# A change to a kernel

A Trainium2 kernel in raw Bass. Each change is traced through the code before it is run; then its result is given, and at the end why.

## The inputs

From the reference program:

~~~python
kernel_name = 'mk_metaformer_d2_conv_nchw256_r4_a414dd'
~~~

The reference program's inputs, by name, type and shape:

~~~text
x: float32 [8, 64, 16, 16]
L0_conv_w_off: float32 [27, 64, 3, 3]
L0_conv_b_off: float32 [27]
L0_conv_w: float32 [64, 64, 3, 3]
L0_conv_b: float32 [64]
L0_conv_gamma: float32 [64]
L0_conv_beta: float32 [64]
L0_conv_run_mean: float32 [64]
L0_conv_run_var: float32 [64]
L0_ffn_U_i: float32 [64, 64]
L0_ffn_V_i: float32 [64, 64]
L0_ffn_b_i: float32 [64]
L0_ffn_U_f: float32 [64, 64]
L0_ffn_V_f: float32 [64, 64]
L0_ffn_b_f: float32 [64]
L0_ffn_U_c: float32 [64, 64]
L0_ffn_V_c: float32 [64, 64]
L0_ffn_b_c: float32 [64]
L0_ffn_U_o: float32 [64, 64]
L0_ffn_V_o: float32 [64, 64]
L0_ffn_b_o: float32 [64]
L1_conv_offset_w: float32 [27, 64, 3, 3]
L1_conv_offset_b: float32 [27]
L1_conv_dcn_w: float32 [64, 64, 3, 3]
L1_ffn_router_w: float32 [8, 64]
L1_ffn_w1: float32 [8, 682, 64]
L1_ffn_w2: float32 [8, 64, 682]
L1_ffn_w3: float32 [8, 682, 64]
~~~

## The kernel

This version passes the check below. Parts that the changes do not touch are left out, as marked.

~~~python
from contextlib import ExitStack
import concourse.bass as bass
from concourse import mybir
F32 = mybir.dt.float32
F16 = mybir.dt.float16
I32 = mybir.dt.int32
ALU = mybir.AluOpType
ACT = mybir.ActivationFunctionType
AX = mybir.AxisListType
B, C, H, W = 8, 64, 16, 16
T = H * W
BQ = B // 2
COLS = BQ * T
P = 2 * C
TAPS = 9
OFF = 3 * TAPS
PW = W + 2
PADN = PW * PW
NP = 6
KG = 3
MATS = 2 * TAPS * 2
TG = 4
NG = MATS // TG
LAG = 4
NEXT = LAG - 1
TL = 5
RING = 3
SR = 6
SSCALE = 1024.0
ZTOP = 8
STEPS = H * W
CHUNK = 256
E = 8
HID = 682
FT = HID // 128
REST = HID % 128
PAIRS = E // 2
PT = 2 * FT + 1
PH = PT * 128
# ... lines 40 to 42 left out
PAIRK = 2 * PH // CHUNK + W2B * C // CHUNK
MAX0 = 4
POWER = MAX0 + W13K + W2K
SPLIT = (POWER + 16, POWER + 30 + 2 * PAIRK)
MLAG = 3
MR = 4
KTOP = 14
XSCALE = 256.0
ZSCALE = 2.0 ** (ZTOP - KTOP) / XSCALE
WTOP = 14
HSCALE = 2.0 ** 15 / (2 * C) ** 2
NCH = 4
CH = B * T // NCH
JJ = CH // 128
def build(nc, x, consts, conv_w, conv_b, sample_w, bn, lstm_u, lstm_v, lstm_b, router, w13, w2, out):
    with ExitStack() as ctx:
        def sb(name, shape, dt=F32):
            return ctx.enter_context(nc.sbuf_tensor(name, shape, dt))
        def sem(name):
            return ctx.enter_context(nc.semaphore(name))
        bank = [ctx.enter_context(nc.psum_tensor(f"bank{i}", [P, 512], F32)) for i in range(8)]
        tent_c = sb("tent_c", [P, 2, 2, TAPS, 16])
        ident = sb("ident", [P, P])
        mean_w = sb("mean_w", [P, P])
        rank_c = sb("rank_c", [P, E])
# ... lines 68 to 82 left out
        dist = sb("dist", [P, 2, 2 * TAPS, 16])
        far = sb("far", [P, 2, 2 * TAPS, 16])
        tent = [sb(f"tent{p}", [P, 2, 2 * TAPS, 16]) for p in range(2)]
        tentx = [sb(f"tentx{p}", [P, 2, TAPS, 16]) for p in range(2)]
        st = [sb(f"st{p}", [P, 2, TAPS, 256]) for p in range(2)]
        spare = sb("spare", [P, 640])
        shi = sb("shi", [P, SR, TG, 128], F16)
        zw = [sb(f"zw{p}", [P, 2, TAPS, 2, C], F16) for p in range(2)]
        osb = sb("osb", [P, 2, 2, 2, C])
        cmax = sb("cmax", [P, 2])
        cpow = sb("cpow", [1, 3, 2])
        csc = sb("csc", [P, 2, 2])
        ores = sb("ores", [P, T])
        lu = sb("lu", [P, 2, 192])
        lv = sb("lv", [C, 192])
        lb = sb("lb", [1, 192])
        ones = sb("ones", [1, 128])
        hr = sb("hr", [C, 2 * W, B])
        scan_io = sb("scan_io", [C, 2 * B * 3 + 8])
        cell = bank[7][0:C, 0:B * 3].rearrange("p (b k) -> p b k", k=3)
        scan_add = scan_io[:, 0:24]
        scan_mul = scan_io[:, 26:50]
        scan_one = scan_io[:, 0:52].rearrange("p (a n) -> p a n", a=2)[:, :, 0:24] \
            .rearrange("p a (b k) -> p a b k", k=3)[:, :, :, 1]
        scan_ig = scan_io[:, 0:56].rearrange("p (a n) -> p a n", a=2)[:, :, 0:24] \
            .rearrange("p a (b k) -> p a b k", k=3)[:, :, :, 0]
        scan_hc = scan_add.rearrange("p (b k) -> p b k", k=3)[:, :, 2]
        tcell = sb("tcell", [C, B])
        tog = sb("tog", [C, B])
        hup = sb("hup", [P, 2, BQ, W])
        rw = sb("rw", [P, 2 * E])
        wmax = sb("wmax", [P, 2])
        wpart = sb("wpart", [P, W13K + W2K])
        wpow = sb("wpow", [1, 3, 2])
        wsc = sb("wsc", [P, 8])
        w13s = sb("w13s", [P, PAIRS, 2 * PH])
        wh = [sb(f"wh{q}", [P, 2 * PH], F16) for q in range(2)]
        wl = [sb(f"wl{q}", [P, 2 * PH], F16) for q in range(2)]
        w2f = sb("w2f", [P, PAIRS, W2B, C])
        w2p = [sb(f"w2p{q}", [P, W2B, 2, C], F16) for q in range(2)]
        hid = sb("hid", [P, MR, 512])
        def over(t, at, shape, dt=F32):
            n = 1
            for size in shape[1:]:
                n *= size
            flat = t.rearrange("p a b c -> p (a b c)")
            if dt == F16:
                return flat[:, at:at + n // 2].bitcast(F16)
            return flat[:, at:at + n]
# ... lines 132 to 147 left out
        def place(p, g):
            return (NG * p + g) % SR
        S = {}
        def s(name):
            if name not in S:
                S[name] = sem(name)
            return S[name]
        for l in range(2):
            for n in ("pads", "flat", "taps", "conv_done", "om_sb", "omt_ps", "omt_sb", "z_ps", "z_act",
                      "z_dve", "sig", "tent", "st_ready", "tr_done", "s_high", "s_low", "sz_done",
                      "dist", "far", "tents", "osb", "out_ps", "out_sb", "res"):
                s(f"c{l}_{n}")
        for l in range(4):
            for n in ("mean", "xc", "sq", "var", "sd", "rs", "rb", "rt", "xn"):
                s(f"n{l}_{n}")
        for n in ("ld_const", "ld_mean", "ld_x", "ld_conv", "ld_lstm", "ld_w13", "ld_late", "ld_w2",
                  "zero", "bn_a", "bn_d",
                  "c_max", "c_tr", "c_pow", "c_bc", "c_scale",
                  "w_part", "w_max", "w_tr", "w_pow", "w_bc", "w_scale", "w_fac", "w_high", "w_split", "w_stored", "l_scaled",
                  "l_gi", "l_o", "l_act", "l_oact", "l_c", "l_tc", "l_h", "l_hc", "l_up", "l_res", "l_init",
                  "m_w0", "m_w1", "m_high", "m_scaled", "m_parts", "m_log", "m_max", "m_exp", "m_sm", "m_ge",
                  "m_h", "m_silu", "m_hid", "m_hh", "m_hl", "m_zero", "m_y", "m_acc", "m_sum", "m_tr",
                  "m_out", "st_out"):
            s(n)
        def pixels(t, p0, p1, b4):
            return t[p0:p1, bass.ts(b4, T)]
        block = ctx.enter_context(nc.Block())
        @block.sync
        def _(sp):
            for hf in range(2):
                sp.dma_start(xs[hf * C:hf * C + C, :].rearrange("c (b t) -> c b t", b=BQ), x[hf])\
                    .then_inc(s("ld_x"), 16)
            sp.dma_start(convw[0][:, :, :, :], conv_w[0]).then_inc(s("ld_conv"), 16)
            sp.dma_start(convb[:, :], conv_b).then_inc(s("ld_conv"), 16)
            sp.dma_start(samw[0][:, :], sample_w[0]).then_inc(s("ld_conv"), 16)
            sp.dma_start(bnp[:, :], bn).then_inc(s("ld_conv"), 16)
            sp.dma_start(rank_c[:, :], consts[:, 2 * P:2 * P + E]).then_inc(s("ld_const"), 16)
            sp.dma_start(tent_c[:, :, :, :, :].rearrange("p a b c d -> p (a b c d)"),
# ... lines 186 to 197 left out
            def parts(q):
                kept = w13s[:, 2 + q, :].bitcast(F16).rearrange("p (k n) -> p k n", k=2)
                kept2 = w2f[:, 2 + q, :, :].rearrange("p a c -> p (a c)").bitcast(F16)
                used2 = w2p[q][:, :, :, :].rearrange("p a k c -> p (a k c)")
                return ((kept[:, 0, :], wh[q][:, :]), (kept[:, 1, :], wl[q][:, :]), (kept2, used2))
            for q in range(2):
                sp.wait_ge(s("w_split"), q + 1)
                for kept, used in parts(q):
                    sp.dma_start(kept, used).then_inc(s("w_stored"), 16)
            for q in range(2):
                sp.wait_ge(s("w_stored"), 96)
                sp.wait_ge(s("m_h"), 2 * NCH * PT * (q + 1))
                sp.wait_ge(s("m_y"), NCH * (q + 1))
                for kept, used in parts(q):
                    sp.dma_start(used, kept).then_inc(s(f"m_w{q}"), 16)
            for q in range(2):
                sp.wait_ge(s("m_out"), q + 1)
# ... lines 215 to 218 left out
            sp.wait_ge(s("st_out"), 64)
        @block.tensor
        def _(pe):
            def norm(l, ready, middle=None, end=None):
                for wait_sem, v in ready:
                    pe.wait_ge(s(wait_sem), v)
                for j in range(2):
                    nc.tensor.matmul(bank[j][:, :], mean_w[:, :], xs[:, j * 512:j * 512 + 512],
                                     start=True, stop=True).then_inc(s(f"n{l}_mean"), 1)
                for j in range(8):
                    if j % 4 == 0:
                        pe.wait_ge(s(f"n{l}_sq"), j // 4 + 1)
                    mm = nc.tensor.matmul(bank[2][:, 2 * j:2 * j + 2], sq[:, j * 128:j * 128 + 128],
                                          mean_w[:, 0:P:C], start=(j == 0), stop=True, skip_group_check=True)
                mm.then_inc(s(f"n{l}_var"), 1)
                if middle:
                    middle()
                pe.wait_ge(s(f"n{l}_rb"), 1)
                for j in range(8):
                    mm = nc.tensor.transpose(bank[j // 4][:, j % 4 * 128:j % 4 * 128 + 128],
                                             sq[:, j * 128:j * 128 + 128], ident[:, :])
                    if j % 4 == 3:
                        mm.then_inc(s(f"n{l}_rt"), 1)
                if end:
                    end()
            def conv(l):
                c = f"c{l}_"
                def offsets(m, half):
# ... lines 247 to 252 left out
                    for j in range(half * NP // 2, (half + 1) * NP // 2):
                        ky, kx = j // 2, 2 * (j % 2)
                        mm = nc.tensor.matmul(bank[0][0:OFF, 0:T], convw[l][:, p, j, :],
                                              img[:, ky:ky + H, kx:kx + W], start=(j == 0), stop=(j == NP - 1))
                    if half == 1:
                        mm.then_inc(s(c + "conv_done"), 1)
                def turn_offsets(m):
                    pe.wait_ge(s(c + "om_sb"), m + 1)
                    for t in range(2):
                        mm = nc.tensor.transpose(bank[0][:, 256 + t * OFF:256 + (t + 1) * OFF],
                                                 om[:, t * 128:t * 128 + 128], ident[0:OFF, 0:OFF])
                    mm.then_inc(s(c + "omt_ps"), 1)
                def taps(m, half):
                    p = m % 2
                    pe.wait_ge(s(c + "flat"), 2 * m + 2)
                    if m + half > 0:
                        pe.wait_ge(s(c + "z_dve"), 4 * m + 2 * half)
                    src = flat[p][:, half * 128:half * 128 + 128]
                    for j, k0, k1 in ((0, 0, TL), (1, TL, TAPS)):
                        for part in range(2):
                            mm = nc.tensor.matmul(bank[1 + j][:, 0:(k1 - k0) * C], src,
                                                  samp[l][:, part, k0 * C:k1 * C],
                                                  start=(part == 0), stop=(part == 1))
                        mm.then_inc(s(c + "z_ps"), 1)
                def turn_weights(m, g):
                    last = TG * g + TG - 1
                    pe.wait_ge(s(c + "st_ready"), 6 * m + last // (2 * KG) + 1)
                    if NG * m + g >= RING:
                        pe.wait_ge(s(c + "s_low"), NG * m + g - RING + 1)
                    for k in range(TG):
                        t, tap, half = (TG * g + k) // 18, (TG * g + k) % 18 // 2, k % 2
                        mm = nc.tensor.transpose(bank[3 + g % RING][:, k * 128:k * 128 + 128],
                                                 st[m % 2][:, t, tap, half * 128:half * 128 + 128], ident[:, :])
                    mm.then_inc(s(c + "tr_done"), 1)
                def sums(m, h):
# ... lines 288 to 293 left out
                    for k in range(TG):
# ... lines 295 to 297 left out
                        for part in (shi, slo):
                            mm = nc.tensor.matmul(bank[6][:, lo:lo + 2 * C], part[:, place(p, h), k, :],
                                                  zw[p][:, half, tap, :, :].rearrange("p k c -> p (k c)"),
                                                  start=(p == 0 and a == 0 and part is shi), stop=(a % 18 == 17),
                                                  skip_group_check=True)
                    mm.then_inc(s(c + "sz_done"), 1)
                def turn(i):
                    pe.wait_ge(s(c + "osb"), i + 1)
                    if i > 0:
                        pe.wait_ge(s(c + "out_sb"), i)
                    for t in range(2):
                        for k in range(2):
                            mm = nc.tensor.matmul(bank[7][:, t * 128:t * 128 + 128],
                                                  osb[:, t, k, :, :].rearrange("p h c -> p (h c)"), ident[:, :],
                                                  start=(t == 0 and k == 0), stop=(k == 1), skip_group_check=True)
                    mm.then_inc(s(c + "out_ps"), 1)
                offsets(0, 0)
# ... lines 315 to 344 left out
            def turn_max():
                pe.wait_ge(s("c_max"), 2)
                for k in range(2):
                    nc.tensor.transpose(bank[3][0:1, k * 128:k * 128 + 128], cmax[:, k:k + 1], ident[:, :])\
                        .then_inc(s("c_tr"), 1)
            def spread():
                pe.wait_ge(s("l_init"), 1)
                pe.wait_ge(s("c_pow"), 3)
                nc.tensor.matmul(bank[3][:, 256:258], ones[:, :], cpow[:, 2, :], start=True, stop=True)\
                    .then_inc(s("c_bc"), 1)
            norm(0, [("ld_x", 32)], turn_max, spread)
# ... lines 356 to 358 left out
            def gates_x(r, k):
# ... lines 360 to 363 left out
                if part == 0:
                    nc.tensor.matmul(bk[0:C, col:col + 128], lb[:, lo:lo + C], ones[:, :],
                                     start=(gate != 1), stop=False, skip_group_check=True)
                else:
                    hf = part - 1
                    rhs = xn[:, :].rearrange("p (b t) -> p b t", b=BQ)[:, :, r * W:r * W + W]
                    nc.tensor.matmul(bk[0:C, col + hf * C:col + hf * C + C], lu[:, hf, lo:lo + C], rhs,
                                     start=False, stop=False, skip_group_check=True)
            def biases():
                pe.wait_ge(s("ld_lstm"), 16 * 3)
                pe.wait_ge(s("l_init"), 3)
                pe.wait_ge(s("l_scaled"), 4)
                for gate in range(3):
                    gates_x(0, 3 * gate)
            norm(1, [("c0_res", BQ)], biases)
            pe.wait_ge(s("n1_xn"), 2)
            def largest_weights():
                pe.wait_ge(s("w_max"), 2)
                for k in range(2):
                    nc.tensor.transpose(bank[0][0:1, k * 128:k * 128 + 128], wmax[:, k:k + 1], ident[:, :])\
                        .then_inc(s("w_tr"), 1)
            def spread_scales():
                pe.wait_ge(s("w_pow"), 3)
                nc.tensor.matmul(bank[1][:, 0:2], ones[:, :], wpow[:, 2, :], start=True, stop=True)\
                    .then_inc(s("w_bc"), 1)
            for k in range(9):
                if k % 3 > 0:
                    gates_x(0, k)
            for n in range(STEPS):
                r, t = n // W, n % W
                pe.wait_ge(s("l_h"), n + 1)
                prev = hr[:, (n - 1) % (2 * W), :]
                both = bank[3 + r % 2][0:C, 0:256].rearrange("p (k b t) -> p k t b", k=2, t=W)
                go = bank[5 + r % 2][0:C, 0:128].rearrange("p (b t) -> p t b", t=W)[:, t, :]
                nc.tensor.matmul(both[:, 0, t, :], lv[:, C:2 * C], prev, start=False, stop=True,
                                 skip_group_check=True)
                nc.tensor.matmul(both[:, 1, t, :], lv[:, 0:C], prev, start=False, stop=True,
                                 skip_group_check=True).then_inc(s("l_gi"), 1)
                nc.tensor.matmul(go, lv[:, 2 * C:3 * C], prev, start=False, stop=True,
                                 skip_group_check=True).then_inc(s("l_o"), 1)
                if n == POWER + 2:
                    largest_weights()
# ... lines 406 to 409 left out
            pe.wait_ge(s("ld_late"), 32)
            norm(2, [("l_res", H)])
            pe.wait_ge(s("n2_xn"), 2)
            conv(1)
            norm(3, [("c1_res", BQ)])
            for j in range(8):
                if j % 4 == 0:
                    pe.wait_ge(s("n3_xn"), j // 4 + 1)
                mm = nc.tensor.matmul(bank[6][:, j * 16:j * 16 + 16], xn[:, j * 128:j * 128 + 128], rw[:, :],
                                      start=(j == 0), stop=True, skip_group_check=True)
            mm.then_inc(s("m_log"), 1)
            pe.wait_ge(s("m_parts"), 2)
            U = 2 * NCH * PT
            with pe.Fori(0, PAIRS // 2) as i:
                def first(u):
                    q, ch, k0 = u // (NCH * PT), u // PT % NCH, u % PT * 128
                    tok = slice(ch * CH, ch * CH + CH)
                    if u % (NCH * PT) == 0:
                        pe.wait_ge(s(f"m_w{q}"), 48 * i + 48)
                    pe.wait_ge(s("m_hid"), U * i + u + 1)
                    for k in range(2):
                        col = k * PH + k0
                        bk = bank[2 * k + u % 2]
                        nc.tensor.matmul(bk[:, :], wh[q][:, col:col + 128], xp[:, tok], start=True, stop=False)
                        nc.tensor.matmul(bk[:, :], wl[q][:, col:col + 128], xp[:, tok], start=False, stop=True)\
                            .then_inc(s("m_h"), 1)
                def second(u):
# ... lines 437 to 442 left out
                    for j in range(JJ):
                        lo = j % 2 * 4 * C + k * 2 * C
                        for part in (hh, hl):
                            mm = nc.tensor.matmul(bank[4 + 2 * (g % 2) + j // 2][:, lo:lo + n],
                                                  part[:, u % MR, j * 128:j * 128 + 128], rhs,
                                                  start=(t == 0 and j % 2 == 0 and part is hh),
                                                  stop=(t == PT - 1), skip_group_check=True)
                    if t == PT - 1:
                        mm.then_inc(s("m_y"), 1)
# ... lines 452 to 456 left out
            for j in range(8):
                if j % 4 == 0:
                    pe.wait_ge(s("m_sum"), j // 4 + 1)
                mm = nc.tensor.transpose(bank[6 + j // 4][:, j % 4 * 128:j % 4 * 128 + 128],
                                         sq[:, j * 128:j * 128 + 128], ident[:, :])
                if j % 4 == 3:
                    mm.then_inc(s("m_tr"), 1)
        @block.scalar
        def _(act):
            act.dma_start(mean_w[:, :], consts[:, 0:P]).then_inc(s("ld_mean"), 16)
            act.dma_start(ident[:, :], consts[:, P:2 * P]).then_inc(s("ld_mean"), 16)
            def norm(l, eps, following):
                nc.scalar.preload_act_table(ACT.Sqrt)
                for j in range(2):
                    col = slice(j * 512, j * 512 + 512)
                    act.wait_ge(s(f"n{l}_xc"), j + 1)
                    nc.scalar.activation(sq[:, col], xc[:, col], ACT.Square).then_inc(s(f"n{l}_sq"), 1)
                act.wait_ge(s(f"n{l}_var"), 1)
                nc.scalar.activation(dev[:, :], bank[2][:, 0:16], ACT.Sqrt, bias=epsc[:, eps:eps + 1])\
                    .then_inc(s(f"n{l}_sd"), 1)
                nc.scalar.preload_act_table(following)
            def conv(l):
                c = f"c{l}_"
                def pads(m):
                    p, b4 = m % 2, m // 2
                    own, other = C * p, C * (1 - p)
                    if m > 1:
                        act.wait_ge(s(c + "conv_done"), m - 1)
                    src = pixels(xn, own, own + C, b4).rearrange("c (y x) -> c y x", x=W)
                    for lo, x0 in ((own, 1), (other, 0)):
                        dst = pad[p][lo:lo + C, :].rearrange("c (y x) -> c y x", x=PW)
                        nc.scalar.copy(dst[:, 1:1 + H, x0:x0 + W], src).then_inc(s(c + "pads"), 1)
                def offsets(m):
                    act.wait_ge(s(c + "conv_done"), m + 1)
                    nc.scalar.activation(om[:, :], bank[0][0:OFF, 0:T], ACT.Identity,
                                         bias=convb[:, l:l + 1]).then_inc(s(c + "om_sb"), 1)
                def turned(m):
                    p = m % 2
                    if m > 1:
                        act.wait_ge(s(c + "tent"), m - 1)
                    act.wait_ge(s(c + "omt_ps"), m + 1)
                    nc.scalar.copy(omt[p][:, :, :].rearrange("p t k -> p (t k)"), bank[0][:, 256:256 + 2 * OFF])\
                        .then_inc(s(c + "omt_sb"), 1)
                    act.wait_ge(s(c + "omt_sb"), m + 1)
                    nc.scalar.activation(sig[p][:, :, :], omt[p][:, :, 2 * TAPS:OFF], ACT.Sigmoid)\
                        .then_inc(s(c + "sig"), 1)
                def tents(m):
                    act.wait_ge(s(c + "dist"), m + 1)
                    nc.scalar.activation(far[:, :, :, :], dist[:, :, :, :], ACT.Abs).then_inc(s(c + "far"), 1)
                    act.wait_ge(s(c + "far"), m + 1)
                    if m > 1:
                        act.wait_ge(s(c + "st_ready"), 6 * (m - 1))
                    nc.scalar.activation(tent[m % 2][:, :, :, :], far[:, :, :, :], ACT.Relu, scale=-1.0,
                                         bias=epsc[:, 2:3]).then_inc(s(c + "tents"), 1)
                def taps(m, half):
                    for j, k0, k1 in ((0, 0, TL), (1, TL, TAPS)):
                        act.wait_ge(s(c + "z_ps"), 4 * m + 2 * half + j + 1)
                        nc.scalar.activation(zw[m % 2][:, half, k0:k1, 0, :],
                                             bank[1 + j][:, 0:(k1 - k0) * C].rearrange("p (k c) -> p k c", c=C),
                                             ACT.Copy, scale=ZSCALE).then_inc(s(c + "z_act"), 1)
                def high(m, g):
                    act.wait_ge(s(c + "tr_done"), NG * m + g + 1)
                    if NG * m + g >= SR:
                        act.wait_ge(s(c + "sz_done"), NG * m + g - SR + 1)
                    nc.scalar.activation(shi[:, place(m % 2, g), :, :].rearrange("p k n -> p (k n)"),
                                         bank[3 + g % RING][:, :], ACT.Copy, scale=SSCALE)\
                        .then_inc(s(c + "s_high"), 1)
                def summed(i):
                    act.wait_ge(s(c + "sz_done"), NG * (2 * i + 2))
                    if i > 0:
                        act.wait_ge(s(c + "out_ps"), i)
                    for p in range(2):
                        ins = nc.scalar.copy(osb[:, :, :, p, :],
                                             bank[6][:, p * 256:p * 256 + 256]
                                             .rearrange("p (t k c) -> p t k c", t=2, k=2))
                    ins.then_inc(s(c + "osb"), 1)
                def result(i):
                    act.wait_ge(s(c + "out_ps"), i + 1)
                    if i > 0:
                        act.wait_ge(s(c + "res"), i)
                    if l == 0:
                        nc.scalar.activation(ores[:, :], bank[7][:, 0:T], ACT.Relu, scale=bnw[:, 0:1],
                                             bias=bnw[:, 4:5]).then_inc(s(c + "out_sb"), 1)
                    else:
                        nc.scalar.activation(ores[:, :], bank[7][:, 0:T], ACT.Copy, scale=csc[:, 1, 1:2])\
                            .then_inc(s(c + "out_sb"), 1)
# ... lines 543 to 584 left out
            conv(0)
            norm(1, 1, ACT.Tanh)
            def high_part(k):
                e, c = (2, 3, 0, 1)[k // PAIRK], k % PAIRK
                q = e % 2
                if k == 0:
                    act.wait_ge(s("w_scale"), 2)
                if k == 2 * PAIRK:
                    act.wait_ge(s("w_stored"), 96)
                if c < 2 * PH // CHUNK:
                    col = slice(c * CHUNK, c * CHUNK + CHUNK)
                    nc.scalar.activation(wh[q][:, col], w13s[:, e, col], ACT.Copy, scale=wsc[:, 0:1])\
                        .then_inc(s("w_high"), 1)
                else:
                    a = (c - 2 * PH // CHUNK) * (CHUNK // C)
                    row = slice(a, a + CHUNK // C)
                    nc.scalar.activation(w2p[q][:, row, 0, :], w2f[:, e, row, :], ACT.Copy, scale=wsc[:, 1:2])\
                        .then_inc(s("w_high"), 1)
            def lift(r, hf):
                if r >= 2:
                    act.wait_ge(s("l_res"), r - 1)
                nc.scalar.activation(hup[C * hf:C * hf + C, r % 2, :, :],
                                     hr[:, r % 2 * W:r % 2 * W + W, BQ * hf:BQ * hf + BQ].rearrange("p t b -> p b t"),
                                     ACT.Copy, scale=0.5).then_inc(s("l_up"), 1)
            act.wait_ge(s("l_init"), 3)
            for n in range(STEPS):
                r, t = n // W, n % W
                both = bank[3 + r % 2][0:C, 0:256].rearrange("p (k b t) -> p k t b", k=2, t=W)[:, :, t, :]
                go = bank[5 + r % 2][0:C, 0:128].rearrange("p (b t) -> p t b", t=W)[:, t, :]
                act.wait_ge(s("l_gi"), n + 1)
                nc.scalar.activation(scan_ig, both, ACT.Tanh).then_inc(s("l_act"), 1)
                act.wait_ge(s("l_o"), n + 1)
                nc.scalar.activation(tog[:, :], go, ACT.Tanh).then_inc(s("l_oact"), 1)
                act.wait_ge(s("l_c"), n + 1)
                nc.scalar.activation(tcell[:, :], cell[:, :, 2], ACT.Tanh, scale=0.5).then_inc(s("l_tc"), 1)
                if r > 0 and 1 <= t <= 2:
                    lift(r - 1, t - 1)
                for part in range(2):
                    if SPLIT[part] <= n < SPLIT[part] + 2 * PAIRK:
                        high_part(2 * PAIRK * part + n - SPLIT[part])
            act.wait_ge(s("l_h"), STEPS + 1)
            for hf in range(2):
                lift(H - 1, hf)
            norm(2, 0, ACT.Sigmoid)
            conv(1)
            norm(3, 1, ACT.Exp)
            act.wait_ge(s("n3_xn"), 2)
            for hf in range(2):
                nc.scalar.activation(xp[hf * C:hf * C + C, hf * COLS:hf * COLS + COLS],
# ... lines 634 to 639 left out
            U = 2 * NCH * PT
            with act.Fori(0, PAIRS // 2) as i:
                def high(u):
                    act.wait_ge(s("m_hid"), U * i + u + 3)
                    nc.scalar.copy(hh[:, u % MR, :], hid[:, u % MR, :]).then_inc(s("m_hh"), 1)
                for u in range(U):
                    act.wait_ge(s("m_h"), 2 * U * i + 2 * u + 1)
                    nc.scalar.activation(silu[:, u % 2, :], bank[u % 2][:, :], ACT.Silu, scale=wsc[:, 4:5])\
                        .then_inc(s("m_silu"), 1)
                    if u > 0:
# ... lines 650 to 652 left out
        def _(gp):
# ... lines 654 to 658 left out
            def conv(l):
                c = f"c{l}_"
                def outer(m):
                    p = m % 2
                    gp.wait_ge(s(c + "tents"), m + 1)
                    gp.wait_ge(s(c + "tent"), m + 1)
                    if m > 1:
                        gp.wait_ge(s(c + "tr_done"), NG * (m - 1))
                    for t in range(2):
                        for k in range(0, TAPS, KG):
                            ty = tent[p][:, t, k:k + KG, :].unsqueeze(3).broadcast_to([P, KG, 16, 16])
                            tx = tentx[p][:, t, k:k + KG, :].unsqueeze(2).broadcast_to([P, KG, 16, 16])
                            nc.gpsimd.tensor_tensor(
                                st[p][:, t, k:k + KG, :].rearrange("p k (y x) -> p k y x", x=16), ty, tx, ALU.mult)\
                                .then_inc(s(c + "st_ready"), 1)
                def add(i):
                    gp.wait_ge(s(c + "out_sb"), i + 1)
                    nc.gpsimd.tensor_tensor(pixels(xs, 0, P, i), pixels(xs, 0, P, i), ores[:, :], ALU.add)\
                        .then_inc(s(c + "res"), 1)
                for m in range(B):
                    outer(m)
                    if m % 2 == 1 and m > 1:
                        add((m - 3) // 2)
                add(BQ - 1)
            conv(0)
            gp.wait_ge(s("ld_lstm"), 48)
# ... lines 685 to 701 left out
            U = 2 * NCH * PT
# ... lines 703 to 708 left out
        def _(dve):
            def norm(l, first=None, second=None):
                for j in range(2):
                    col = slice(j * 512, j * 512 + 512)
                    dve.wait_ge(s(f"n{l}_mean"), j + 1)
                    nc.vector.tensor_tensor(xc[:, col], xs[:, col], bank[j][:, :], ALU.subtract)\
                        .then_inc(s(f"n{l}_xc"), 1)
                if first:
                    first()
                dve.wait_ge(s(f"n{l}_sd"), 1)
                nc.vector.reciprocal(dev[:, :], dev[:, :]).then_inc(s(f"n{l}_rs"), 1)
                dve.wait_ge(s(f"n{l}_rs"), 1)
                nc.vector.tensor_copy(sq[:, :].rearrange("p (k c) -> p k c", c=C),
                                      dev[:, :].unsqueeze(2).broadcast_to([P, 16, C])).then_inc(s(f"n{l}_rb"), 1)
                if second:
                    second()
                for j in range(2):
                    col = slice(j * 512, j * 512 + 512)
                    dve.wait_ge(s(f"n{l}_rt"), j + 1)
                    nc.vector.tensor_tensor(xn[:, col], xc[:, col], bank[j][:, :], ALU.mult)\
                        .then_inc(s(f"n{l}_xn"), 1)
            def conv(l):
# ... lines 731 to 743 left out
                def tap_images(m, half):
                    for j, k0, k1 in ((0, 0, TL), (1, TL, TAPS)):
                        dve.wait_ge(s(c + "z_act"), 4 * m + 2 * half + j + 1)
                        nc.vector.scalar_tensor_tensor(
                            out=zw[m % 2][:, half, k0:k1, 1, :],
                            in0=bank[1 + j][:, 0:(k1 - k0) * C].rearrange("p (k c) -> p k c", c=C),
                            scalar=ZSCALE, in1=zw[m % 2][:, half, k0:k1, 0, :],
                            op0=ALU.mult, op1=ALU.subtract).then_inc(s(c + "z_dve"), 1)
                def distances(m):
                    dve.wait_ge(s(c + "omt_sb"), m + 1)
                    if m > 0:
                        dve.wait_ge(s(c + "far"), m)
                    shift = omt[m % 2][:, :, 0:2 * TAPS].unsqueeze(3).broadcast_to([P, 2, 2 * TAPS, 16])
                    nc.vector.tensor_tensor(dist[:, :, :, :], tent_c[:, :, :, :, :].rearrange("p t a k n -> p t (a k) n"),
                                            shift, ALU.add).then_inc(s(c + "dist"), 1)
                def weighted(m):
                    p = m % 2
                    dve.wait_ge(s(c + "tents"), m + 1)
                    dve.wait_ge(s(c + "sig"), m + 1)
                    nc.vector.tensor_tensor(tentx[p][:, :, :, :], tent[p][:, :, TAPS:2 * TAPS, :],
                                            sig[p][:, :, :].unsqueeze(3).broadcast_to([P, 2, TAPS, 16]), ALU.mult)\
                        .then_inc(s(c + "tent"), 1)
                def low(m, g):
                    dve.wait_ge(s(c + "s_high"), NG * m + g + 1)
                    nc.vector.scalar_tensor_tensor(out=slo[:, place(m % 2, g), :, :].rearrange("p k n -> p (k n)"),
                                                   in0=bank[3 + g % RING][:, :], scalar=SSCALE,
                                                   in1=shi[:, place(m % 2, g), :, :].rearrange("p k n -> p (k n)"),
                                                   op0=ALU.mult, op1=ALU.subtract).then_inc(s(c + "s_low"), 1)
# ... lines 772 to 793 left out
                            tap_images(m + 1, 1)
            def largest():
                dve.wait_ge(s("ld_conv"), 80)
                dve.wait_ge(s("ld_late"), 32)
                for l in range(2):
                    nc.vector.tensor_reduce(cmax[:, l:l + 1], samw[l][:, :], AX.X,
                                            ALU.max, apply_absolute_value=True).then_inc(s("c_max"), 1)
            def power(name, pw, src, top):
                dve.wait_ge(s(f"{name}_tr"), 2)
                nc.vector.reduce_max(pw[:, 0, :], src[0:1, 0:256].rearrange("p (k n) -> p k n", k=2), AX.X)\
                    .then_inc(s(f"{name}_pow"), 1)
                dve.wait_ge(s(f"{name}_pow"), 1)
                nc.vector.tensor_scalar(pw[:, 1, :], pw[:, 0, :], 2.0 ** -100, 2.0 ** -top, ALU.max, ALU.mult)\
                    .then_inc(s(f"{name}_pow"), 1)
                dve.wait_ge(s(f"{name}_pow"), 2)
                nc.vector.tensor_scalar(pw[:, 2, :].bitcast(I32), pw[:, 1, :].bitcast(I32), 0x7F800000, None,
                                        ALU.bitwise_and).then_inc(s(f"{name}_pow"), 1)
            nc.vector.memset(ones[:, :], 1.0).then_inc(s("l_init"), 1)
            nc.vector.memset(scan_io[:, :], 0.0).then_inc(s("l_init"), 1)
            dve.wait_ge(s("l_init"), 2)
            nc.vector.memset(scan_one, 1.0).then_inc(s("l_init"), 1)
            nc.vector.memset(hr[:, 2 * W - 1, :], 0.0).then_inc(s("l_h"), 1)
            norm(0, largest, lambda: power("c", cpow, bank[3], KTOP))
            dve.wait_ge(s("c_bc"), 1)
            nc.vector.reciprocal(csc[:, :, 0], bank[3][:, 256:258]).then_inc(s("c_scale"), 1)
            nc.vector.tensor_scalar(csc[:, :, 1], bank[3][:, 256:258], 2.0 ** (KTOP - ZTOP) / SSCALE, None,
                                    ALU.mult).then_inc(s("c_scale"), 1)
            def split_taps(l):
                dve.wait_ge(s("c_scale"), 2)
                nc.vector.tensor_scalar(samp[l][:, 0, :], samw[l][:, :], csc[:, l, 0:1], None, ALU.mult)\
                    .then_inc(s(f"c{l}_taps"), 1)
                dve.wait_ge(s(f"c{l}_taps"), 1)
                nc.vector.scalar_tensor_tensor(out=samp[l][:, 1, :], in0=samw[l][:, :], scalar=csc[:, l, 0:1],
                                               in1=samp[l][:, 0, :], op0=ALU.mult, op1=ALU.subtract)\
                    .then_inc(s(f"c{l}_taps"), 1)
            dve.wait_ge(s("bn_a"), 1)
            nc.vector.reciprocal(bnw[:, 1:2], bnw[:, 0:1]).then_inc(s("bn_d"), 1)
            dve.wait_ge(s("bn_d"), 1)
            nc.vector.tensor_tensor(bnw[:, 2:3], bnw[:, 1:2], bnp[:, 0:1], ALU.mult).then_inc(s("bn_d"), 1)
            nc.vector.tensor_tensor(bnw[:, 3:4], bnp[:, 4:5], bnp[:, 2:3], ALU.subtract).then_inc(s("bn_d"), 1)
            dve.wait_ge(s("bn_d"), 3)
            nc.vector.tensor_tensor(bnw[:, 5:6], bnw[:, 3:4], bnw[:, 2:3], ALU.mult).then_inc(s("bn_d"), 1)
            dve.wait_ge(s("bn_d"), 4)
            nc.vector.tensor_tensor(bnw[:, 4:5], bnw[:, 5:6], bnp[:, 1:2], ALU.add).then_inc(s("bn_d"), 1)
            dve.wait_ge(s("c_scale"), 2)
            nc.vector.tensor_tensor(bnw[:, 0:1], bnw[:, 2:3], csc[:, 0, 1:2], ALU.mult).then_inc(s("bn_d"), 1)
            dve.wait_ge(s("ld_const"), 32)
            conv(0)
            norm(1)
            def largest_part(k):
                if k == 0:
                    dve.wait_ge(s("ld_w13"), 16 * 2 * PAIRS)
                    dve.wait_ge(s("ld_w2"), 16 * PAIRS)
                if k < W13K:
                    part = w13s[:, :, :].rearrange("p e n -> p (e n)")[:, k * CHUNK:k * CHUNK + CHUNK]
                else:
                    part = w2f[:, :, :, :].rearrange("p e a c -> p (e a c)")
                    part = part[:, (k - W13K) * CHUNK:(k - W13K) * CHUNK + CHUNK]
                nc.vector.tensor_reduce(wpart[:, k:k + 1], part, AX.X, ALU.max, apply_absolute_value=True)\
                    .then_inc(s("w_part"), 1)
            def scales(k):
                if k < 2:
                    dve.wait_ge(s("w_part"), W13K + W2K)
                    part = wpart[:, 0:W13K] if k == 0 else wpart[:, W13K:W13K + W2K]
                    nc.vector.reduce_max(wmax[:, k:k + 1], part, AX.X).then_inc(s("w_max"), 1)
                elif k == 4:
                    power("w", wpow, bank[0], WTOP)
                elif k == 9:
                    dve.wait_ge(s("w_bc"), 1)
                    nc.vector.tensor_copy(wsc[:, 2:4], bank[1][:, 0:2]).then_inc(s("w_scale"), 1)
                elif k == 10:
                    nc.vector.reciprocal(wsc[:, 0:2], bank[1][:, 0:2]).then_inc(s("w_scale"), 1)
                elif k == 11:
                    dve.wait_ge(s("w_scale"), 2)
                    nc.vector.tensor_scalar(wsc[:, 4:5], wsc[:, 2:3], 1 / XSCALE, None, ALU.mult)\
                        .then_inc(s("w_fac"), 1)
                elif k == 12:
                    nc.vector.tensor_scalar(wsc[:, 5:6], wsc[:, 0:1], HSCALE / XSCALE / 4.0 ** WTOP, None, ALU.mult)\
                        .then_inc(s("w_fac"), 1)
                elif k == 13:
                    nc.vector.scalar_tensor_tensor(out=wsc[:, 6:7], in0=wsc[:, 2:3], scalar=4.0 ** WTOP / HSCALE,
                                                   in1=wsc[:, 2:3], op0=ALU.mult, op1=ALU.mult)\
                        .then_inc(s("w_fac"), 1)
                elif k == 14:
                    dve.wait_ge(s("w_fac"), 3)
                    nc.vector.tensor_tensor(wsc[:, 7:8], wsc[:, 6:7], wsc[:, 3:4], ALU.mult).then_inc(s("w_fac"), 1)
            def low_part(k):
                e, c = (2, 3, 0, 1)[k // PAIRK], k % PAIRK
                q = e % 2
                dve.wait_ge(s("w_high"), k + 1)
                if c < 2 * PH // CHUNK:
                    col = slice(c * CHUNK, c * CHUNK + CHUNK)
                    nc.vector.scalar_tensor_tensor(out=wl[q][:, col], in0=w13s[:, e, col], scalar=wsc[:, 0:1],
                                                   in1=wh[q][:, col], op0=ALU.mult, op1=ALU.subtract)
                else:
                    a = (c - 2 * PH // CHUNK) * (CHUNK // C)
                    row = slice(a, a + CHUNK // C)
                    ins = nc.vector.scalar_tensor_tensor(out=w2p[q][:, row, 1, :], in0=w2f[:, e, row, :],
                                                         scalar=wsc[:, 1:2], in1=w2p[q][:, row, 0, :],
                                                         op0=ALU.mult, op1=ALU.subtract)
                    if c == PAIRK - 1 and k < 2 * PAIRK:
                        ins.then_inc(s("w_split"), 1)
                    elif c == PAIRK - 1:
                        ins.then_inc(s(f"m_w{q}"), 48)
            xsv = xs[:, :].rearrange("p (b t) -> p b t", b=BQ)
            def residual(r):
                dve.wait_ge(s("l_up"), 2 * (r + 1))
                row = slice(r * W, r * W + W)
                nc.vector.tensor_tensor(xsv[:, :, row], xsv[:, :, row], hup[:, r % 2, :, :], ALU.add)\
                    .then_inc(s("l_res"), 1)
            dve.wait_ge(s("l_init"), 3)
            for n in range(STEPS):
                r, t = n // W, n % W
                if n > 0:
                    dve.wait_ge(s("l_hc"), n)
                dve.wait_ge(s("l_act"), n + 1)
                nc.vector.tensor_tensor_scan(cell[:, :, :].rearrange("p b k -> p (b k)"),
                                             scan_mul, scan_add, 0.0, ALU.mult, ALU.add).then_inc(s("l_c"), 1)
                dve.wait_ge(s("l_oact"), n + 1)
                dve.wait_ge(s("l_tc"), n + 1)
                nc.vector.scalar_tensor_tensor(out=hr[:, n % (2 * W), :], in0=tog[:, :], scalar=1.0, in1=tcell[:, :],
                                               op0=ALU.add, op1=ALU.mult).then_inc(s("l_h"), 1)
                if n < STEPS - 1:
                    dve.wait_ge(s("l_h"), n + 2)
                    nc.vector.scalar_tensor_tensor(out=scan_hc, in0=hr[:, n % (2 * W), :], scalar=0.5,
                                                   in1=cell[:, :, 2], op0=ALU.mult, op1=ALU.mult)\
                        .then_inc(s("l_hc"), 1)
                if r > 0 and t == 4:
                    residual(r - 1)
                if MAX0 <= n < POWER:
                    largest_part(n - MAX0)
                elif POWER <= n < POWER + 15:
                    scales(n - POWER)
                for part in range(2):
                    if SPLIT[part] < n <= SPLIT[part] + 2 * PAIRK:
                        low_part(2 * PAIRK * part + n - 1 - SPLIT[part])
            residual(H - 1)
            norm(2)
            conv(1)
            dve.sem_inc(s("m_hid"), 2)
            dve.sem_inc(s("m_acc"), 4)
            norm(3)
            def col(k):
                return gt[:, k, :, :]
            def wide(a):
                return a.unsqueeze(2).broadcast_to([P, 16, E])
            red = [small[:, k, :] for k in range(8)]
            sm = [0]
            def note(ins):
                sm[0] += 1
                ins.then_inc(s("m_sm"), 1)
                dve.wait_ge(s("m_sm"), sm[0])
# ... lines 946 to 952 left out
            note(nc.vector.reduce_sum(red[1], col(0), AX.X))
            note(nc.vector.reciprocal(red[2], red[1]))
            note(nc.vector.tensor_tensor(col(2), col(0), wide(red[2]), ALU.mult))
            note(nc.vector.reduce_max(red[3], col(2), AX.X))
# ... lines 957 to 960 left out
            note(nc.vector.scalar_tensor_tensor(out=col(6), in0=col(5), scalar=-2.0, in1=col(2),
                                                op0=ALU.mult, op1=ALU.add))
            note(nc.vector.reduce_max(red[5], col(6), AX.X))
            note(nc.vector.tensor_tensor(col(3), col(6), wide(red[5]), ALU.is_equal))
# ... lines 965 to 967 left out
            note(nc.vector.scalar_tensor_tensor(out=red[6], in0=red[3], scalar=1e-9, in1=red[5],
                                                op0=ALU.add, op1=ALU.add))
            note(nc.vector.reciprocal(red[7], red[6]))
            note(nc.vector.tensor_tensor(col(5), col(5), wide(red[3]), ALU.mult))
            note(nc.vector.tensor_tensor(col(7), col(7), wide(red[5]), ALU.mult))
            note(nc.vector.tensor_tensor(col(5), col(5), col(7), ALU.add))
            note(nc.vector.tensor_tensor(g1[:, :, :, :].rearrange("p j h e -> p (j h) e"), col(5),
                                         wide(red[7]), ALU.mult))
            note(nc.vector.tensor_scalar(g1[:, :, :, :], g1[:, :, :, :], wsc[:, 7:8], None, ALU.mult))
            dve.wait_ge(s("m_zero"), 1)
            U = 2 * NCH * PT
            with dve.Fori(0, PAIRS // 2) as i:
                def gather(g, n):
# ... lines 981 to 983 left out
                    for jj in range(n % 2 * 2, n % 2 * 2 + 2):
                        j, hf = g % 2 * JJ + jj, g // 2 % 2
                        mm = nc.vector.scalar_tensor_tensor(
                            out=acc[:, j, hf, :],
                            in0=bank[4 + 2 * (g % 2) + jj // 2][:, (2 * (jj % 2) + k) * 128:][:, 0:128],
                            scalar=ge[:, g // NCH, j, hf, k:k + 1], in1=acc[:, j, hf, :],
                            op0=ALU.mult, op1=ALU.add)
                    if n % 2 == 1:
                        mm.then_inc(s("m_acc"), 1)
# ... lines 993 to 997 left out
                for u in range(U):
                    dve.wait_ge(s("m_silu"), U * i + u + 1)
                    dve.wait_ge(s("m_h"), 2 * U * i + 2 * u + 2)
                    nc.vector.scalar_tensor_tensor(out=hid[:, u % MR, :], in0=bank[2 + u % 2][:, :],
                                                   scalar=wsc[:, 5:6], in1=silu[:, u % 2, :],
                                                   op0=ALU.mult, op1=ALU.mult).then_inc(s("m_hid"), 1)
                    if MLAG <= u % PT < MLAG + 4 and u > PT:
# ... lines 1005 to 1009 left out
            for q in range(2):
                half = slice(8 * q, 8 * q + 8)
                nc.vector.tensor_tensor(sq[:, q * 512:q * 512 + 512].rearrange("p (g c) -> p g c", c=C),
                                        parts[:, half, 0, :], parts[:, half, 1, :], ALU.add).then_inc(s("m_sum"), 1)
            for q in range(2):
                dve.wait_ge(s("m_tr"), q + 1)
                nc.vector.tensor_tensor(xs[:, q * 512:q * 512 + 512], xs[:, q * 512:q * 512 + 512],
                                        bank[6 + q][:, :], ALU.add).then_inc(s("m_out"), 1)
def kernel(**inputs):
    import numpy as np
# ... lines 1020 to 1029 left out
    tents = np.stack([cy, cx], 2).reshape(P, -1)
    mean = np.kron(np.eye(2), np.ones((C, C))) / C
    rank = np.tile(E - np.arange(E), (P, 1))
    consts = np.concatenate([mean, np.eye(P), rank, tents], 1).astype(f)
    def halves(t, fill):
        return np.stack([np.concatenate([t, fill], 0), np.concatenate([fill, t], 0)], 1)
    def conv_weights(w, order):
        w = w[order]
        main = np.stack([w[:, :, ky, kx] for ky in range(3) for kx in (0, 2)], 0)
        zero = np.zeros_like(w[:, :, 0, 0])
        side = np.stack([t for ky in range(3) for t in (w[:, :, ky, 1], zero)], 0)
        return halves(main.transpose(2, 0, 1), side.transpose(2, 0, 1))
    def sample_weights(w):
        t = w.transpose(1, 2, 3, 0).reshape(C, TAPS * C)
        return np.concatenate([t, t], 0)
# ... lines 1045 to 1050 left out
    bn = np.concatenate([bn, bn], 0)
    gates = ("c", "i", "o")
    u = np.concatenate([a["L0_ffn_U_" + k] for k in gates], 1)
    lstm_u = halves(u, np.zeros_like(u))
    lstm_v = np.concatenate([a["L0_ffn_V_" + k] for k in gates], 1)
# ... lines 1056 to 1077 left out
    dram = {k: nc.dram_tensor(k, v.shape, F32, kind="ExternalInput").ap() for k, v in arrays.items()}
    out = nc.dram_tensor("out", (B, C, H, W), F32, kind="ExternalOutput").ap()
# ... lines 1080 to 1084 left out
~~~

## The check

Each version is built for the chip and then run in the instruction-level simulator with its race detector on. The run must end, and the outputs must be finite and agree with the reference within bounds. A version can fail by a data race, a semaphore race, a deadlock, NaN or inf, wrong values, a read of memory that it has not written, or a refusal by the build. The simulator fills memory that was never written with NaN and refuses most reads of bytes that still belong to an earlier tile.

## Change 1, to the kernel above

~~~diff
--- before.py
+++ after.py
@@ -98,16 +98,12 @@
         lb = sb("lb", [1, 192])
         ones = sb("ones", [1, 128])
         hr = sb("hr", [C, 2 * W, B])
-        scan_io = sb("scan_io", [C, 2 * B * 3 + 8])
+        scan_add = sb("scan_add", [C, B, 3])
         cell = bank[7][0:C, 0:B * 3].rearrange("p (b k) -> p b k", k=3)
-        scan_add = scan_io[:, 0:24]
-        scan_mul = scan_io[:, 26:50]
-        scan_one = scan_io[:, 0:52].rearrange("p (a n) -> p a n", a=2)[:, :, 0:24] \
-            .rearrange("p a (b k) -> p a b k", k=3)[:, :, :, 1]
-        scan_ig = scan_io[:, 0:56].rearrange("p (a n) -> p a n", a=2)[:, :, 0:24] \
-            .rearrange("p a (b k) -> p a b k", k=3)[:, :, :, 0]
-        scan_hc = scan_add.rearrange("p (b k) -> p b k", k=3)[:, :, 2]
-        tcell = sb("tcell", [C, B])
+        gates = bank[0][0:C, 0:B * 3]
+        gate_in = gates.rearrange("p (b k) -> p k b", k=3)
+        kept = scan_add[:, :, 2]
+        tcell = bank[1][0:C, 0:B]
         tog = sb("tog", [C, B])
         hup = sb("hup", [P, 2, BQ, W])
         rw = sb("rw", [P, 2 * E])
@@ -164,7 +160,7 @@
                   "zero", "bn_a", "bn_d",
                   "c_max", "c_tr", "c_pow", "c_bc", "c_scale",
                   "w_part", "w_max", "w_tr", "w_pow", "w_bc", "w_scale", "w_fac", "w_high", "w_split", "w_stored", "l_scaled",
-                  "l_gi", "l_o", "l_act", "l_oact", "l_c", "l_tc", "l_h", "l_hc", "l_up", "l_res", "l_init",
+                  "l_gi", "l_o", "l_act", "l_oact", "l_c", "l_tc", "l_h", "l_hc", "l_up", "l_res", "l_init", "l_zero",
                   "m_w0", "m_w1", "m_high", "m_scaled", "m_parts", "m_log", "m_max", "m_exp", "m_sm", "m_ge",
                   "m_h", "m_silu", "m_hid", "m_hh", "m_hl", "m_zero", "m_y", "m_acc", "m_sum", "m_tr",
                   "m_out", "st_out"):
@@ -380,11 +376,11 @@
             def largest_weights():
                 pe.wait_ge(s("w_max"), 2)
                 for k in range(2):
-                    nc.tensor.transpose(bank[0][0:1, k * 128:k * 128 + 128], wmax[:, k:k + 1], ident[:, :])\
+                    nc.tensor.transpose(bank[2][0:1, k * 128:k * 128 + 128], wmax[:, k:k + 1], ident[:, :])\
                         .then_inc(s("w_tr"), 1)
             def spread_scales():
                 pe.wait_ge(s("w_pow"), 3)
-                nc.tensor.matmul(bank[1][:, 0:2], ones[:, :], wpow[:, 2, :], start=True, stop=True)\
+                nc.tensor.matmul(bank[2][:, 256:258], ones[:, :], wpow[:, 2, :], start=True, stop=True)\
                     .then_inc(s("w_bc"), 1)
             for k in range(9):
                 if k % 3 > 0:
@@ -606,13 +602,13 @@
                 nc.scalar.activation(hup[C * hf:C * hf + C, r % 2, :, :],
                                      hr[:, r % 2 * W:r % 2 * W + W, BQ * hf:BQ * hf + BQ].rearrange("p t b -> p b t"),
                                      ACT.Copy, scale=0.5).then_inc(s("l_up"), 1)
-            act.wait_ge(s("l_init"), 3)
+            act.wait_ge(s("l_zero"), 1)
             for n in range(STEPS):
                 r, t = n // W, n % W
                 both = bank[3 + r % 2][0:C, 0:256].rearrange("p (k b t) -> p k t b", k=2, t=W)[:, :, t, :]
                 go = bank[5 + r % 2][0:C, 0:128].rearrange("p (b t) -> p t b", t=W)[:, t, :]
                 act.wait_ge(s("l_gi"), n + 1)
-                nc.scalar.activation(scan_ig, both, ACT.Tanh).then_inc(s("l_act"), 1)
+                nc.scalar.activation(gate_in[:, 1:3, :], both, ACT.Tanh).then_inc(s("l_act"), 1)
                 act.wait_ge(s("l_o"), n + 1)
                 nc.scalar.activation(tog[:, :], go, ACT.Tanh).then_inc(s("l_oact"), 1)
                 act.wait_ge(s("l_c"), n + 1)
@@ -809,9 +805,9 @@
                 nc.vector.tensor_scalar(pw[:, 2, :].bitcast(I32), pw[:, 1, :].bitcast(I32), 0x7F800000, None,
                                         ALU.bitwise_and).then_inc(s(f"{name}_pow"), 1)
             nc.vector.memset(ones[:, :], 1.0).then_inc(s("l_init"), 1)
-            nc.vector.memset(scan_io[:, :], 0.0).then_inc(s("l_init"), 1)
+            nc.vector.memset(scan_add[:, :, :], 1.0).then_inc(s("l_init"), 1)
             dve.wait_ge(s("l_init"), 2)
-            nc.vector.memset(scan_one, 1.0).then_inc(s("l_init"), 1)
+            nc.vector.memset(kept, 0.0).then_inc(s("l_init"), 1)
             nc.vector.memset(hr[:, 2 * W - 1, :], 0.0).then_inc(s("l_h"), 1)
             norm(0, largest, lambda: power("c", cpow, bank[3], KTOP))
             dve.wait_ge(s("c_bc"), 1)
@@ -840,6 +836,7 @@
             dve.wait_ge(s("ld_const"), 32)
             conv(0)
             norm(1)
+            nc.vector.memset(gates, 0.0).then_inc(s("l_zero"), 1)
             def largest_part(k):
                 if k == 0:
                     dve.wait_ge(s("ld_w13"), 16 * 2 * PAIRS)
@@ -857,12 +854,12 @@
                     part = wpart[:, 0:W13K] if k == 0 else wpart[:, W13K:W13K + W2K]
                     nc.vector.reduce_max(wmax[:, k:k + 1], part, AX.X).then_inc(s("w_max"), 1)
                 elif k == 4:
-                    power("w", wpow, bank[0], WTOP)
+                    power("w", wpow, bank[2], WTOP)
                 elif k == 9:
                     dve.wait_ge(s("w_bc"), 1)
-                    nc.vector.tensor_copy(wsc[:, 2:4], bank[1][:, 0:2]).then_inc(s("w_scale"), 1)
+                    nc.vector.tensor_copy(wsc[:, 2:4], bank[2][:, 256:258]).then_inc(s("w_scale"), 1)
                 elif k == 10:
-                    nc.vector.reciprocal(wsc[:, 0:2], bank[1][:, 0:2]).then_inc(s("w_scale"), 1)
+                    nc.vector.reciprocal(wsc[:, 0:2], bank[2][:, 256:258]).then_inc(s("w_scale"), 1)
                 elif k == 11:
                     dve.wait_ge(s("w_scale"), 2)
                     nc.vector.tensor_scalar(wsc[:, 4:5], wsc[:, 2:3], 1 / XSCALE, None, ALU.mult)\
@@ -908,14 +905,14 @@
                     dve.wait_ge(s("l_hc"), n)
                 dve.wait_ge(s("l_act"), n + 1)
                 nc.vector.tensor_tensor_scan(cell[:, :, :].rearrange("p b k -> p (b k)"),
-                                             scan_mul, scan_add, 0.0, ALU.mult, ALU.add).then_inc(s("l_c"), 1)
+                                             gates, scan_add[:, :, :].rearrange("p b k -> p (b k)"), 0.0, ALU.mult, ALU.add).then_inc(s("l_c"), 1)
                 dve.wait_ge(s("l_oact"), n + 1)
                 dve.wait_ge(s("l_tc"), n + 1)
                 nc.vector.scalar_tensor_tensor(out=hr[:, n % (2 * W), :], in0=tog[:, :], scalar=1.0, in1=tcell[:, :],
                                                op0=ALU.add, op1=ALU.mult).then_inc(s("l_h"), 1)
                 if n < STEPS - 1:
                     dve.wait_ge(s("l_h"), n + 2)
-                    nc.vector.scalar_tensor_tensor(out=scan_hc, in0=hr[:, n % (2 * W), :], scalar=0.5,
+                    nc.vector.scalar_tensor_tensor(out=kept, in0=hr[:, n % (2 * W), :], scalar=0.5,
                                                    in1=cell[:, :, 2], op0=ALU.mult, op1=ALU.mult)\
                         .then_inc(s("l_hc"), 1)
                 if r > 0 and t == 4:
~~~

### Trace

1. Hunks in order.
   - (a) `scan_io` and its views go. `scan_add` becomes an SBUF tensor [C, 8, 3], `gates` is bank[0][0:64, 0:24], `gate_in` is its k-major view, `kept` is `scan_add[:, :, 2]`, and `tcell` is bank[1][0:64, 0:8].
   - (b) One more semaphore, `l_zero`.
   - (c) `largest_weights` writes bank[2] columns 0:256 and `spread_scales` writes bank[2] columns 256:258.
   - (d) ScalarE waits on `l_zero` 1 instead of `l_init` 3, and its first Tanh writes `gate_in[:, 1:3, :]`.
   - (e) The start memsets are `scan_add` to 1.0 and `kept` to 0.0.
   - (f) `memset(gates, 0.0)` after `norm(1)` on VectorE.
   - (g) `power("w", ...)`, the copy and the reciprocal read bank[2].
   - (h) The scan takes `gates` and `scan_add`; the `l_hc` producer writes `kept`.

2. Does the recurrence still compute the same thing? In the old layout `scan_one` has stride 26, so it sets add[b,1] and mul[b,1] to 1. `scan_ig` has stride 28: both[0] lands on add[b,0], and both[1] at 28+3b, which is mul[b,2] because mul starts at 26. With i and c for the two tanh values, the states are 0·s+i = i, then 1·i+1, then c·(i+1)+hc. In the new layout mul = [0, i, c] and add = [1, 1, kept], so the states are 1, then i·1+1, then c·(i+1)+kept. These are equal at k=2, the only column read (`cell[:, :, 2]`). For b=1 the state entering k=0 is multiplied by 0, so batches stay separate, provided it is finite.

3. Are the shapes right? `gate_in` is [64, 3, 8] with steps 1 and 3; `[:, 1:3, :]` is [64, 2, 8]. `both` is "p k t b" taken at t, also [64, 2, 8], with k=0 fed by `lv[:, C:2*C]` (i) and k=1 by `lv[:, 0:C]` (c). The order matches step 2. The scan has 24 elements in both inputs and in the output.

4. Are the operands legal? The PSUM page allows a VectorE instruction one tensor input from PSUM; a second reads as zeros. The scan has `gates` in PSUM and `scan_add` in SBUF. The `hr` product has `tog` in SBUF and `tcell` in PSUM. The `kept` product has `hr` in SBUF and `cell` in PSUM. Each has exactly one. ScalarE writes to banks 0 and 1 are fp32, as is the memset, so the 4-byte write rule holds.

5. Who writes the k=0 column of `gates` before the first scan? Only the memset in (f). ScalarE waits `act.wait_ge(s("l_zero"), 1)` before its first Tanh, and the scan waits `l_act` 1, so memset, Tanh, scan form a chain of completions. The same-queue read after write is therefore covered by more than queue order. After that nobody writes k=0 during the loop: Tanh touches k=1,2 only.

6. Does the memset meet earlier users of bank 0? The PE transposes into banks 0 and 1 in `norm(1)`, and VectorE waits `n1_rt` 1 and 2 before its two `xn` products. The j=0 product reads bank 0, the j=1 product bank 1, then the memset comes. It is a write behind an earlier read on one strict-FIFO engine with one product between; the warning on the VectorE page concerns a read of a fresh result, not this direction. ScalarE's PSUM access in `norm(1)` is bank 2. The PE next writes the gate banks (the bank choice inside `gates_x` is left out); printed consumers use banks 3 to 6. `largest_weights`, which used bank 0, has moved.

7. Bank 1 at n=0: `tcell` is written after `l_c` 1, which follows the j=1 product's read, also ordered through `n1_xn` 2 to PE to `l_gi`. Its first read waits `l_tc` 1. It is written before it is read.

8. Rewrites inside the loop. At n=0 the PE waits `l_h` 1 (the memset of `hr`), gives `l_gi` 1, Tanh writes bank 0, the scan gives `l_c` 1, ScalarE reads bank 7 and writes bank 1, and VectorE waits `l_tc` 1 and gives `l_h` 2. At n=1 Tanh needs `l_gi` 2, behind PE's `l_h` 2, so the bank 0 scan read and bank 1 read of n=0 are finished. At n=100 Tanh needs `l_gi` 101, which needs `l_h` 101, given by the `hr` product of n=99. At n=255 it needs `l_h` 256, given at n=254. The pattern holds throughout.

9. Bank collisions in the loop? While Tanh of n+1 writes bank 0, VectorE may run the `kept` product (bank 7), `residual`, `largest_part` or `low_part` (SBUF), or `scales` (bank 2). While ScalarE writes bank 1 and reads bank 7, VectorE stands at `l_oact`/`l_tc`, with the scan complete. No pair shares a bank.

10. `kept`: the write at n follows the scan at n, and the next scan waits `l_hc` n+1. The old code had the same data path in another buffer. The initial values: `dve.wait_ge(s("l_init"), 2)` separates the 1.0 and 0.0 memsets, and `l_init` 3 is awaited before VectorE's loop. ScalarE no longer touches these bytes, so losing its `l_init` wait uncovers nothing printed. PE's waits on 1 and 3 still see three increments.

11. Bank 2 for the weight scales. The last user was `norm(1)`'s Sqrt; `n1_sd` leads to `n1_rs`, `n1_rb`, and PE waits `n1_rb`. Transposes go to 0:256 at n=POWER+2; VectorE reads after `w_tr` 2. `spread_scales` waits `w_pow` 3, which comes after the reduce of 0:256, so the start flag and write meet no reader (its call line is left out, but the wait is printed). VectorE reads 256:258 after `w_bc` 1. The clearing of written bits hurts no group: both uses are single writes.

12. Exit to `norm(2)`. PE writes banks 0 and 1 after `l_res` 16, which comes through `l_up` 32 and `l_h` 257, past the last scan and `tcell` read. Bank 2's last reads gave `w_scale` 2, awaited by ScalarE in `high_part(0)`, ahead of `l_up`. That is ordered too.

13. Names. `kept` is also a local in the sync block's function and in `parts`, which cannot rebind the outer name used on VectorE. `gates` in `kernel` belongs to another function. Semaphores total about 146, under the 256 on the core, of which some are reserved. SBUF shrinks.

14. Weighing: no printed line gives a fault. The riskiest new access is the bank 0 scan operand with its memset, closed by `act.wait_ge(s("l_zero"), 1)` together with `dve.wait_ge(s("l_act"), n + 1)`; the residual doubt is the memset standing directly behind the `xn` products. The forecast is a pass.

Verdict before the run: it passes the check (chance of passing: 86 in 100).

### Result

The version failed with a data race.

~~~text
RaceCondition: Single-core race (core 0)
WRITE(bank0) without proper synchronization with prior op READ(bank0) which is DVE instruction #166, but this WRITE is only synchronized with DVE instructions through #165.
Prior Instruction I-9574 : DVE TensorTensor wait:S[n1_rt]>=1 out=[dt.float32@xn_set:[[1024, 128], [1, 512]]] in=[dt.float32@xc_set:[[1024, 128], [1, 512]], dt.float32@bank0_set:[[512, 128], [1, 512]]] op=AluOpType.mult  update:S[n1_xn]++1
Current Instruction I-9577 : DVE Memset out=[dt.float32@bank0_set:[[512, 64], [1, 24]]] mode=Const constant=0  update:S[l_zero]++1
~~~

## Trying a fix

The message sets the WRITE(bank0) of I-9577, the Memset of `gates` in 64 partitions by 24 columns, against the READ(bank0) of I-9574, the j=0 `xn` product of `norm(1)`, DVE instruction #166; the write is synchronized only through #165. In `norm(1)` each product waits `n1_rt` and gives `n1_xn`, but VectorE waits on no `n1_xn` value before `nc.vector.memset(gates, 0.0)`. Queue order does not prove that the read finished. Step 6 saw this pair and wrongly let FIFO order cover it. The added memset set it off. It needs a completion wait in front; `n1_xn` 2 covers both products, and later waits on ScalarE or PE would come too late. Two other new writes, `kept` behind `l_init` 2 and `tcell` behind `n1_xn` 2 through `l_gi`, are already ordered.

~~~diff
--- before.py
+++ after.py
@@ -837,4 +837,5 @@
             conv(0)
             norm(1)
+            dve.wait_ge(s("n1_xn"), 2)
             nc.vector.memset(gates, 0.0).then_inc(s("l_zero"), 1)
             def largest_part(k):
~~~

Both `n1_xn` increments come from VectorE's own products, which precede the wait and need only `n1_rt`, so the wait cannot deadlock and the memset starts after both reads have completed. No third increment of `n1_xn` exists to disturb the count. The remaining risk is a second fault hidden behind this one, in the loop's use of banks 0 and 1 or in bank 2; the printed waits order those accesses, so a pass is likely. Chance of passing: 90 in 100.

The patched version passed the check.

The run confirms that waiting for `n1_xn` 2 in front of the memset removes the race, and the check finds no second fault; the patched version was not run on a chip. The forecast for the other accesses rested in part on left-out lines: the bank choice inside `gates_x` and the call of `spread_scales` are not printed. It cures the fault with more order than needed: the j=1 product reads bank 1, which the memset does not touch, so a count of 1 would cover the bank 0 read.

## Why change 1 failed

The race detector wants a VectorE write ordered by a wait or an explicit drain after an earlier VectorE read of the same bytes. Before the change, the next printed writer of bank 0 was TensorE, behind `pe.wait_ge(s("n1_xn"), 2)`.

On a chip the race is likely harmless (not run). VectorE is strict FIFO, and a 512-column product stands between read and memset. The Trainium skill's VectorE page measures stale reads after writes, not this direction.

The trace in hindsight. Step 6 went wrong. It found the exact pair and then closed it with "a write behind an earlier read on one strict-FIFO engine with one product between". It assumed that queue order satisfies the detector and that a warning about stale reads excuses the opposite direction.

The kernel's own style pointed the other way: `dve.wait_ge(s("l_init"), 2)` stands between two VectorE memsets of the same bytes, and TensorE's `pe.wait_ge(s("n1_xn"), 2)` shows which completion had to be awaited.

Step 14 repeated the assumption by naming the memset as a residual doubt while forecasting a pass. Step 5's chain orders what comes after the memset, not the read before it. The orderings claimed in steps 7 to 12 for the other accesses to banks 0, 1 and 2 gave no fault once the patched version ran.

To carry over. When a change adds a write over bytes, in SBUF or PSUM, that the same engine read earlier, find a wait or an explicit drain in front of the write that covers the read's completion, a wait either directly or through a chain of waits on other engines. FIFO order and an intervening instruction do not satisfy this race detector.
